# Graph attention layer followed by a feed-forward block and routed experts

A Trainium2 kernel in raw Bass, and a series of changes to it. Each change is traced through the code, then its result is given.

The kernel projects 3125 nodes in 25 tiles of 128, plans 416 edge steps in 26 batches of 16, runs those steps, merges the attention sums, and then applies a feed-forward block and routed experts. In `run_steps` the Pool queue gathers table rows into the three `rows` buffers. The tensor engine transposes scores and one-hot masks, looks up destination scores into `psD`, and sums messages into `psHome` and `psCarry`. The vector engine builds masks, run maxima, exponent arguments and messages, while the scalar engine evacuates PSUM and takes the exponentials. Counting semaphores order the engines, and `Chain` makes the vector engine wait for its own earlier results.

## The inputs

The reference program's inputs, by name, type and shape:

~~~text
x: float32 [3125, 256]
src: int32 [50000]
dst: int32 [50000]
L0_gnn_Wq: float32 [256, 256]
L0_gnn_bq: float32 [256]
L0_gnn_Wk: float32 [256, 256]
L0_gnn_bk: float32 [256]
L0_gnn_Wv: float32 [256, 256]
L0_gnn_bv: float32 [256]
L0_gnn_Wo: float32 [256, 256]
L0_gnn_bo: float32 [256]
L0_gnn_W1: float32 [256, 512]
L0_gnn_b1: float32 [512]
L0_gnn_W2: float32 [512, 256]
L0_gnn_b2: float32 [256]
L0_gnn_bn1_g: float32 [256]
L0_gnn_bn1_b: float32 [256]
L0_gnn_bn2_g: float32 [256]
L0_gnn_bn2_b: float32 [256]
L0_ffn_router_w1: float32 [256, 128]
L0_ffn_router_b1: float32 [128]
L0_ffn_router_w2: float32 [128, 6]
L0_ffn_router_b2: float32 [6]
L0_ffn_expert_w1: float32 [6, 256, 256]
L0_ffn_expert_b1: float32 [6, 256]
L0_ffn_expert_w2: float32 [6, 256, 256]
L0_ffn_expert_b2: float32 [6, 256]
L0_ffn_expert_w3: float32 [6, 256, 256]
L0_ffn_expert_b3: float32 [6, 256]
~~~

## The kernel

This version passes the check below. Parts that the changes do not touch are left out, as marked.

~~~python
from contextlib import ExitStack
import concourse.bass as bass
from concourse import mybir
F32 = mybir.dt.float32
BF16 = mybir.dt.bfloat16
I32 = mybir.dt.int32
ALU = mybir.AluOpType
ACT = mybir.ActivationFunctionType
X = mybir.AxisListType.X
P = 128
N = 3125
D = 256
DC = D // P
HEADS = 8
HD = D // HEADS
E = 50000
NT = -(-N // P)
NTAIL = N - (NT - 1) * P
ET = -(-E // P)
ETAIL = E - (ET - 1) * P
SB = 16
BATCHES = -(-(ET + NT - 1) // SB)
STEPS = BATCHES * SB
TC = 98
TCH = -(-ET // TC)
CP = STEPS // 4
CCH = STEPS // CP
ROW = D + HEADS
AGG = ROW + 2 * HEADS
HOME = ROW + HEADS
G = 4
NG = SB // G
PARTS = 3
RING = 3
BANKS = 3
BIG = 1e30
FAR = 65536.0
EPS = 1e-5
NEG_SLOPE = 0.2
NC = 448
NCH = -(-N // NC)
NCT = N - (NCH - 1) * NC
FF = 512
FC = FF // P
NEXP = 6
RH = 128
def bcast(ap, shape):
    return ap.to_broadcast(shape)
# ... lines 49 to 57 left out
class Alloc:
    def __init__(self, nc, ctx, phase):
        self.nc, self.ctx, self.phase = nc, ctx, phase
    def sb(self, name, shape, dt=F32):
        return self.ctx.enter_context(self.nc.sbuf_tensor(f"{self.phase}_{name}", shape, dt))
    def ps(self, name, shape, dt=F32):
        return self.ctx.enter_context(self.nc.psum_tensor(f"{self.phase}_{name}", shape, dt))
    def sem(self, name):
        return self.ctx.enter_context(self.nc.semaphore(f"{self.phase}_{name}"))
def apart(eng, passed):
    eng.sem_inc(passed, 1)
class Chain:
    def __init__(self, eng, sem):
        self.eng, self.sem, self.n = eng, sem, 0
    def link(self, ins):
        self.mark(ins)
        self.join()
    def mark(self, ins):
        ins.then_inc(self.sem, 1)
        self.n = self.n + 1
    def join(self):
        self.eng.wait_ge(self.sem, self.n)
def project_nodes(nc, a, io, keep):
# ... lines 81 to 112 left out
    def _(sp):
        xv = io["x"][0:(NT - 1) * P, :].rearrange("(j p) d -> p j d", p=P)
        for g in range(5):
            last = min(5 * g + 5, NT - 1)
            sp.dma_start(xN[:, 5 * g:last, :], xv[:, 5 * g:last, :]).then_inc(x_in[g], 16)
        sp.wait_ge(x_pad, 1)
        sp.dma_start(xN[0:NTAIL, NT - 1, :], io["x"][(NT - 1) * P:N, :]).then_inc(x_in[4], 16)
        def store_row(j, k):
            sp.wait_ge(row_ready, j + 1)
            sp.dma_start(io["table"][bass.ds(j * P, P), :], qkv[:, k, 2 * D:]).then_inc(row_out[k], 16)
        in_pairs(sp, NT, store_row)
        sp.wait_ge(row_out[0], 16 * ((NT + 1) // 2))
        sp.wait_ge(row_out[1], 16 * (NT // 2))
    @block.gpsimd
    def _(pool):
        nc.gpsimd.memset(ident[:], 0.0).then_inc(id0, 1)
        pool.wait_ge(id0, 1)
        nc.gpsimd.affine_select(out=ident[:], in_=ident[:], compare_op=ALU.not_equal, fill=1.0, base=0,
                                pattern=[[-1, P]], channel_multiplier=1).then_inc(id_ready, 1)
        def keep_xnT(j, k):
            pool.wait_ge(xnT_ready, j + 1)
            apart(pool, go)
            nc.gpsimd.tensor_copy(xnT[:, :, bass.ds(j * P, P)],
                                  xnT_ring[:, k, :].rearrange("p (c n) -> p c n", c=DC)).then_inc(xnT_kept, 1)
        in_pairs(pool, NT, keep_xnT)
    @block.scalar
    def _(act):
        for n, w in enumerate(("Wq", "Wk", "Wv")):
            act.dma_start(wqkv[:, :, n * D:(n + 1) * D], io[w].rearrange("(c p) n -> p c n", p=P)).then_inc(w_in, 16)
        for n, b in enumerate(("bq", "bk", "bv")):
            act.dma_start(bias[:, n * D:(n + 1) * D], io[b].partition_broadcast(P)).then_inc(w_in, 16)
        act.wait_ge(var_ready, 1)
        nc.scalar.activation(rstd_in[:], rstd[:], ACT.Sqrt).then_inc(std_ready, 1)
        def evacuate(j, k):
            act.wait_ge(xnT_done, j + 1)
            if not isinstance(j, int) or j >= 2:
                act.wait_ge(xnT_kept, j - 1)
                act.wait_ge(qkv_done, j - 1)
            nc.scalar.copy(xnT_ring[:, k, :], psT[k][:, 0:D]).then_inc(xnT_ready, 1)
        in_pairs(act, NT, evacuate)
    @block.vector
    def _(dve):
        c = Chain(dve, chain)
        nc.vector.memset(xN[:, NT - 1, :], 0.0).then_inc(x_pad, 1)
        c.mark(nc.vector.memset(sTab[:, NT, :], 0.0))
        for g in range(5):
            dve.wait_ge(x_in[g], 16 if g < 4 else 32)
            for j in range(5 * g, 5 * g + 5):
                c.mark(nc.vector.bn_stats(stats[:, j, :], xN[:, j, :]))
        c.join()
        for j in range(NT):
            c.mark(nc.vector.bn_aggr(meanvar[:, j, :], stats[:, j, :]))
        c.join()
        nc.vector.tensor_scalar(rstd[:], meanvar[:, :, 1], EPS, None, ALU.add).then_inc(var_ready, 1)
        dve.wait_ge(std_ready, 1)
        c.link(nc.vector.reciprocal(rstd[:], rstd_in[:]))
        dve.wait_ge(w_in, 96)
        base = c.n
        def normalize(j, k):
            if not isinstance(j, int) or j >= 2:
                dve.wait_ge(xnT_done, j - 1)
            nc.vector.tensor_scalar(xn[:, k, :], xN[:, bass.ds(j, 1), :].rearrange("p a d -> p (a d)"), meanvar[:, bass.ds(j, 1), 0],
                                    rstd[:, bass.ds(j, 1)], ALU.subtract, ALU.mult).then_inc(xn_ready, 1)
        def heads(j, k):
            c.n = base + 4 * j
            dve.wait_ge(qkv_done, j + 1)
            if not isinstance(j, int) or j >= 2:
                dve.wait_ge(row_out[k], (j - k) * 8)
            c.link(nc.vector.tensor_tensor(qkv[:, k, 0:3 * D], psQKV[k][:, 0:3 * D], bias[:], ALU.add))
            c.link(nc.vector.tensor_tensor(qk[:, k, :], qkv[:, k, 0:D], qkv[:, k, D:2 * D], ALU.mult))
            s = qkv[:, k, 3 * D:]
            c.link(nc.vector.tensor_reduce(s, qk[:, k, :].rearrange("p (h c) -> p h c", h=HEADS), X, ALU.add))
            c.link(nc.vector.tensor_scalar(s, s, float(HD) ** -0.5, None, ALU.mult))
            nc.vector.tensor_tensor(sTab[:, bass.ds(j, 1), :].rearrange("p a h -> p (a h)"), s, s, ALU.max).then_inc(row_ready, 1)
        normalize(0, 0)
        def step(j, k):
            if not isinstance(j, int) or j + 1 < NT:
                normalize(j + 1, 1 - k)
            heads(j, k)
        in_pairs(dve, NT, step)
    @block.tensor
    def _(pe):
        pe.wait_ge(id_ready, 1)
        pe.wait_ge(w_in, 96)
        def transpose(j, k):
            pe.wait_ge(xn_ready, j + 1)
            if not isinstance(j, int) or j >= 2:
                pe.wait_ge(xnT_ready, j - 1)
            for c in range(DC):
                last = nc.tensor.transpose(psT[k][:, c * P:(c + 1) * P], xn[:, k, c * P:(c + 1) * P], ident[:])
            last.then_inc(xnT_done, 1)
        def product(j, k):
            pe.wait_ge(xnT_ready, j + 1)
            if not isinstance(j, int) or j >= 2:
                pe.wait_ge(row_ready, j - 1)
            for lo, hi in ((0, 512), (512, 768)):
                for c in range(DC):
                    last = nc.tensor.matmul(psQKV[k][:, lo:hi], xnT_ring[:, k, c * P:(c + 1) * P],
                                            wqkv[:, c, lo:hi], start=(c == 0), stop=(c == DC - 1))
            last.then_inc(qkv_done, 1)
        transpose(0, 0)
        def step(j, k):
            if not isinstance(j, int) or j + 1 < NT:
                transpose(j + 1, 1 - k)
            product(j, k)
        in_pairs(pe, NT, step)
def plan_steps(nc, a, io, keep, plan):
# ... lines 220 to 266 left out
    LASTP = ET - 1 - (TCH - 1) * TC
    @block.sync
    def _(sp):
        sp.wait_ge(pads, 3)
        for name, t in (("src", srcI), ("dst", dstI)):
            full = (TCH - 1) * TC * P
            sp.dma_start(t[:, 0:TCH - 1, :], io[name][0:full].rearrange("(c t e) -> t c e", c=TCH - 1, e=P)).then_inc(idx_in, 16)
            sp.dma_start(t[0:LASTP, TCH - 1, :], io[name][full:full + LASTP * P].rearrange("(t e) -> t e", e=P)).then_inc(idx_in, 16)
            sp.dma_start(t[LASTP:LASTP + 1, TCH - 1, 0:ETAIL], io[name][full + LASTP * P:E].rearrange("(t e) -> t e", t=1)).then_inc(idx_in, 16)
        ends = io["dst"][0:(ET - 1) * P].rearrange("(t e) -> t e", e=P)[:, P - 1:P]
        with nc.allow_non_contiguous_dma(reason="one element of each tile"):
            for c in range(TCH):
                lo, hi = max(1, c * TC), min(ET, (c + 1) * TC)
                sp.dma_start(prevI[lo - c * TC:hi - c * TC, c:c + 1], ends[lo - 1:hi - 1, :]).then_inc(idx_in, 16)
    @block.gpsimd
    def _(pool):
        nc.gpsimd.iota(tileI[:], pattern=[[TC, TCH]], base=0, channel_multiplier=1).then_inc(iotas, 1)
        nc.gpsimd.iota(stepI[:], pattern=[[1, STEPS]], base=0, channel_multiplier=0).then_inc(iotas, 1)
        nc.gpsimd.iota(iotaI[:], pattern=[[1, P]], base=0, channel_multiplier=0).then_inc(iotas, 1)
        nc.gpsimd.memset(eyeT[:], 0.0).then_inc(iotas, 1)
        pool.wait_ge(iotas, 4)
        nc.gpsimd.affine_select(out=eyeT[:], in_=eyeT[:], compare_op=ALU.not_equal, fill=1.0, base=0,
                                pattern=[[1, SB], [-1, SB]], channel_multiplier=0).then_inc(iotas, 1)
    def copy_back(act, b):
        act.wait_ge(dT_done, b + 1)
        if b >= 2:
            act.wait_ge(edge_ready, b - 1)
        nc.scalar.copy(dstTs[:, b % 2, :], psDT[b % 2][:, 0:P]).then_inc(dT_copied, 1)
    @block.scalar
    def _(act):
        act.wait_ge(dst_ready, 1)
        for b in range(BATCHES):
            k = b % 2
            if b >= 2:
                act.wait_ge(dT_done, b - 1)
            nc.scalar.copy(dstB[:, k, :, :], bcast(dst[:, b * SB:(b + 1) * SB].unsqueeze(2), [P, SB, HEADS])).then_inc(dstB_ready, 1)
            if b:
                copy_back(act, b - 1)
        copy_back(act, BATCHES - 1)
    @block.vector
    def _(dve):
# ... lines 308 to 329 left out
        for k in range(TCH):
            nc.vector.tensor_scalar(started[:, k, :], bound[0:TC, :], firstKey[:, k:k + 1], None, ALU.is_gt).then_inc(key_ready, 1)
        dve.wait_ge(counted, 1)
        c.link(nc.vector.tensor_scalar(tp[:], psCount[:, 0:STEPS], -1.0, 0.0, ALU.add, ALU.max))
        for k in range(TCH):
            c.mark(nc.vector.tensor_scalar(sel[:, k, :], tp[0:TC, :], tileF[:, k:k + 1], None, ALU.is_equal))
        c.join()
        nc.vector.tensor_tensor(wp[:], stepF[:], tp[:], ALU.subtract).then_inc(sel_ready, 1)
        dve.wait_ge(sel_ready, 1)
        c.mark(nc.vector.tensor_copy(plan["windowI"][:], wp[0:1, :]))
# ... lines 340 to 360 left out
        for b in range(BATCHES):
# ... lines 362 to 364 left out
            c.mark(nc.vector.tensor_scalar(plan["edgeBack"][:, b, P - 1:0:-1], t1[:, 0:P - 1], -BIG, None, ALU.mult))
            nc.vector.tensor_scalar(plan["edge"][:, b, 1:P], t1[:, 0:P - 1], -BIG, None, ALU.mult).then_inc(edge_ready, 1)
            dve.wait_ge(edge_ready, b + 1)
    @block.tensor
    def _(pe):
        pe.wait_ge(key_ready, TCH)
        for k in range(TCH):
            last = nc.tensor.matmul(psCount[:, 0:STEPS], ones[:], started[:, k, :], start=(k == 0), stop=(k == TCH - 1))
        last.then_inc(counted, 1)
        pe.wait_ge(sel_ready, 1)
        for n, rows in enumerate((srcF[:], dstF[:, :, 0:P], dstF[:, :, 1:P + 1], prevB[:], firstB[:])):
            for k in range(TCH):
                last = nc.tensor.matmul(psSel[n][:, 0:STEPS], rows[:, k, :], sel[:, k, :], start=(k == 0), stop=(k == TCH - 1))
            last.then_inc(selected, 1)
        for b in range(BATCHES):
            pe.wait_ge(dstB_ready, b + 1)
            if b >= 2:
                pe.wait_ge(dT_copied, b - 1)
            nc.tensor.transpose(psDT[b % 2][:, 0:P], dstB[:, b % 2, :, :].rearrange("p s h -> p (s h)"), ident[:]).then_inc(dT_done, 1)
def load_dense_weights(nc, sp, sem, io, wts):
    for name, key in (("Wo", "wo"), ("W1", "w1"), ("W2", "w2"), ("router_w1", "rw1")):
        sp.dma_start(wts[key][:], io[name].rearrange("(c p) n -> p c n", p=P)).then_inc(sem, 16)
    sp.dma_start(wts["rw2"][:], io["router_w2"]).then_inc(sem, 16)
    sp.dma_start(wts["rb2"][:], io["router_b2"].partition_broadcast(P)).then_inc(sem, 16)
    sp.dma_start(wts["eb3"][:], io["expert_b3"]).then_inc(sem, 16)
    with nc.allow_non_contiguous_dma(reason="columns of biases"):
        for name, key in (("bo", "bo"), ("b1", "b1"), ("b2", "b2"), ("bn1_g", "g1"), ("bn1_b", "c1"), ("bn2_g", "g2"), ("bn2_b", "c2")):
            sp.dma_start(wts[key][:], io[name].rearrange("(c p) -> p c", p=P)).then_inc(sem, 16)
        sp.dma_start(wts["rb1"][:], io["router_b1"].rearrange("(p c) -> p c", c=1)).then_inc(sem, 16)
        for name, key in (("expert_b1", "eb1"), ("expert_b2", "eb2")):
            for e in range(NEXP):
                sp.dma_start(wts[key][:, e, :], io[name][e, :].rearrange("(c p) -> p c", p=P)).then_inc(sem, 16)
def run_steps(nc, a, io, keep, plan, home, wts):
    ident, sTab = keep["ident"], keep["sTab"]
    rows = [a.sb(f"rows{i}", [P, SB, AGG]) for i in range(RING)]
    srcS = a.sb("src_slots", [P, RING, SB], I32)
    hot16 = a.sb("hot16", [P, NG, G, P], BF16)
    hotT = a.sb("hotT", [P, 2, G, P], BF16)
    sParts = a.sb("s_parts", [P, NT + 1, PARTS, HEADS], BF16)
    sRest = a.sb("s_rest", [P, NT + 1, HEADS])
    hotHome = a.sb("hotHome", [P, 2, G, P])
    carryEye = a.sb("carryEye", [P, RING, SB, SB])
    ss = a.sb("ss", [P, SB, HEADS])
    ssT = a.sb("ssT", [P, P])
    sd = a.sb("sd", [P, SB, HEADS])
    fwd = a.sb("fwd", [P, P])
    bwd = a.sb("bwd", [P, P])
    runT = a.sb("runT", [P, P])
    al = a.sb("al", [P, SB, HEADS])
    am = a.sb("am", [P, SB, HEADS])
    at = a.sb("at", [P, SB, HEADS])
    ar = a.sb("ar", [P, SB, HEADS])
    carrySb = a.sb("carrySb", [SB, RING, AGG])
    ident16 = a.sb("ident16", [P, P], BF16)
    psHot = [a.ps(f"psHot{i}", [P, G, P], BF16) for i in range(2)]
    psS = a.ps("psS", [P, P])
    psM = psS[:].rearrange("p (s h) -> p s h", h=HEADS)
    psD = a.ps("psD", [P, SB, PARTS * HEADS])
    psHome = [a.ps(f"psHome{i}", [P, 512]) for i in range(BANKS)]
    psCarry = a.ps("psCarry", [P, 512])
    gathered = [[a.sem(f"gathered{i}_{g}") for g in range(NG)] for i in range(RING)]
    weights_in = a.sem("weights_in")
    slots_ready = a.sem("slots_ready")
    go = a.sem("pool_passed")
    start = a.sem("start")
    hot_ready = a.sem("hot_ready")
    hotT_done = a.sem("hotT_done")
# ... lines 432 to 450 left out
    def past(b, first=1):
        return not isinstance(b, int) or b >= first
    def more(b, n):
        return not isinstance(b, int) or b + n < BATCHES
    def in_rounds(eng, body):
# ... lines 456 to 460 left out
        for b in range(BATCHES // RING * RING, BATCHES):
            body(b, b % RING, b // RING)
    def windows(engine, b, g):
        _, w = nc.values_load_multi_w_load_instructions(
            plan["windowI"][0:1, bass.ds(b * SB + g * G, G)], engines=[engine], min_val=0, max_val=NT,
            skip_runtime_bounds_check_because="a step minus its tile is a window")
        return w
    @block.gpsimd
    def _(pool):
        def batch(b, k, r):
            if past(b, RING):
                pool.wait_ge(agg_done, b * SB - RING * SB + G)
                apart(pool, go)
            nc.gpsimd.tensor_copy(srcS[:, k, :], plan["srcI"][:, bass.ds(b * SB, SB)]).then_inc(slots_ready, 1)
            pool.wait_ge(slots_ready, b + 1)
            apart(pool, go)
            for s in range(SB):
                if past(b, RING) and s and s % G == 0:
                    pool.wait_ge(agg_done, b * SB - RING * SB + s + G)
                    apart(pool, go)
                pool.indirect_dma_start(rows[k][:, s, 0:ROW], None, io["table"],
                                        bass.IndirectOffsetOnAxis(srcS[:, k, s:s + 1], 0)).then_inc(gathered[k][s // G], 16)
        in_rounds(pool, batch)
    @block.sync
    def _(sp):
        load_dense_weights(nc, sp, weights_in, io, wts)
        def store_carry(b, k, r):
            sp.wait_ge(carry_copied, b + 1)
            sp.dma_start(io["carries"][bass.ds(b * SB, SB), :], carrySb[:, k, :]).then_inc(carry_out[k], 16)
        in_rounds(sp, store_carry)
        for k in range(RING):
            sp.wait_ge(carry_out[k], 16 * len(range(k, BATCHES, RING)))
        sp.wait_ge(weights_in, 16 * (15 + 2 * NEXP))
    @block.scalar
    def _(act):
        def copy_scores(x, k, r):
            for g in range(NG):
                act.wait_ge(gathered[k][g], r * (16 * G) + 16 * G)
            if past(x):
                act.wait_ge(arg_ready, x)
            nc.scalar.copy(ss[:], rows[k][:, :, D:ROW]).then_inc(ss_ready, 1)
        def copy_scores_T(x):
            act.wait_ge(ssT_done, x + 1)
            nc.scalar.copy(ssT[:], psS[:]).then_inc(ssT_ready, 1)
        def copy_hot(x, g):
            act.wait_ge(hotT_done, x * NG + g + 1)
            if past(x) or g >= 2:
                act.wait_ge(sd_done, x * NG + g - 1)
            nc.scalar.copy(hotT[:, g % 2, :, :], psHot[g % 2][:]).then_inc(hotT_ready, 1)
        def exponent(x, k):
            act.wait_ge(arg_ready, x + 1)
            nc.scalar.activation(rows[k][:, :, D:ROW], ar[:], ACT.Exp).then_inc(exp_ready, 1)
        def prepare(x, k, r):
            copy_hot(x, 0)
            copy_hot(x, 1)
            copy_scores(x, k, r)
            copy_scores_T(x)
            copy_hot(x, 2)
            copy_hot(x, 3)
            exponent(x, k)
        def batch(b, k, r):
            if more(b, 1):
                prepare(b + 1, (k + 1) % RING, r + (k + 1) // RING)
            act.wait_ge(agg_done, b * SB + SB)
            if past(b, RING):
                act.wait_ge(carry_out[k], r * 16)
            nc.scalar.copy(carrySb[:, k, :], psCarry[0:SB, 0:AGG]).then_inc(carry_copied, 1)
        prepare(0, 0, 0)
        in_rounds(act, batch)
    LINKS = 8
    @block.vector
    def _(dve):
        c = Chain(dve, chain)
        nc.vector.tensor_copy(ident16[:], ident[:]).then_inc(start, 1)
        c.mark(nc.vector.memset(home[:], 0.0))
        c.link(nc.vector.tensor_copy(sParts[:, :, 0, :], sTab[:]))
        c.link(nc.vector.tensor_tensor(sRest[:], sTab[:], sParts[:, :, 0, :], ALU.subtract))
        c.link(nc.vector.tensor_copy(sParts[:, :, 1, :], sRest[:]))
        c.link(nc.vector.tensor_tensor(sRest[:], sRest[:], sParts[:, :, 1, :], ALU.subtract))
        nc.vector.tensor_copy(sParts[:, :, 2, :], sRest[:]).then_inc(start, 1)
        base = c.n
        def add_home(b, k, s, w):
            n = b * SB + s
            dve.wait_ge(home_done, n + 1)
            if past(b) or s:
                dve.wait_ge(home_added, n)
            h = home[:, bass.ds(w, 1), :].rearrange("p a d -> p (a d)")
            nc.vector.tensor_tensor(h, h, psHome[(k * SB + s) % BANKS][:, 0:HOME], ALU.add).then_inc(home_added, 1)
        def one_hot(x, g):
            if past(x):
                dve.wait_ge(hotT_done, x * NG + g + 1 - NG)
            nc.vector.tensor_tensor(hot16[:, g, :, :], bcast(plan["iota16"][:].unsqueeze(1), [P, G, P]),
                                    bcast(plan["rel16"][:, bass.ds(x * SB + g * G, G)].unsqueeze(2), [P, G, P]),
                                    ALU.is_equal).then_inc(hot_ready, 1)
        def run_maxima(x):
            c.n = base + x * LINKS
            dve.wait_ge(ssT_ready, x + 1)
            edge = plan["edge"][:, bass.ds(x, 1), :].rearrange("p a e -> p (a e)")
            back = plan["edgeBack"][:, bass.ds(x, 1), :].rearrange("p a e -> p (a e)")
            c.mark(nc.vector.tensor_tensor_scan(fwd[:], edge, ssT[:], -BIG, ALU.add, ALU.max))
            c.link(nc.vector.tensor_tensor_scan(bwd[:, ::-1], back, ssT[:, ::-1], -BIG, ALU.add, ALU.max))
            if past(x):
                dve.wait_ge(run_done, x)
            nc.vector.tensor_tensor(runT[:], fwd[:], bwd[:], ALU.max).then_inc(runT_ready, 1)
        def dst_scores(x):
            dve.wait_ge(sd_done, x * NG + NG)
            nc.vector.tensor_reduce(sd[:], psD[:].rearrange("p s (t h) -> p s h t", t=PARTS), X, ALU.add).then_inc(sd_ready, 1)
        def edge_scores(x):
            c.n = base + x * LINKS + 2
            dve.wait_ge(sd_ready, x + 1)
            dve.wait_ge(ss_ready, x + 1)
            if past(x):
                dve.wait_ge(exp_ready, x)
            c.mark(nc.vector.tensor_tensor(at[:], ss[:], sd[:], ALU.add))
            dve.wait_ge(run_done, x + 1)
            c.mark(nc.vector.tensor_tensor(am[:], psM, sd[:], ALU.add))
        def leaky_scores(x, k):
            c.n = base + x * LINKS + 4
            c.join()
            c.mark(nc.vector.scalar_tensor_tensor(al[:], at[:], NEG_SLOPE, at[:], ALU.mult, ALU.max))
            c.mark(nc.vector.scalar_tensor_tensor(am[:], am[:], NEG_SLOPE, am[:], ALU.mult, ALU.max))
            last = bcast(plan["isLast"][:, bass.ds(x * SB, SB)].unsqueeze(2), [P, SB, HEADS])
            c.mark(nc.vector.tensor_tensor(rows[k][:, :, ROW:ROW + HEADS], psM, last, ALU.mult))
            c.mark(nc.vector.tensor_tensor(rows[k][:, :, ROW + HEADS:], sd[:], last, ALU.mult))
        def exponents(x):
            c.n = base + x * LINKS + 8
            c.join()
            nc.vector.tensor_tensor(ar[:], al[:], am[:], ALU.subtract).then_inc(arg_ready, 1)
        def carry_masks(x, k):
            nc.vector.tensor_tensor(carryEye[:, k, :, :], plan["eye"][:],
                                    bcast(plan["isCarry"][:, bass.ds(x * SB, SB)].unsqueeze(2), [P, SB, SB]),
                                    ALU.mult).then_inc(eye_ready, 1)
        def home_one_hot(b, g):
            if past(b) or g >= 2:
                dve.wait_ge(agg_done, b * SB + g * G - G)
            nc.vector.tensor_tensor(hotHome[:, g % 2, :, :], bcast(plan["iota"][:].unsqueeze(1), [P, G, P]),
                                    bcast(plan["relHome"][:, bass.ds(b * SB + g * G, G)].unsqueeze(2), [P, G, P]),
                                    ALU.is_equal).then_inc(msg_ready, 1)
        def messages(b, k, g):
            if g == 0:
                dve.wait_ge(exp_ready, b + 1)
            v = rows[k][:, g * G:g * G + G, 0:D].rearrange("p s (h c) -> p s h c", h=HEADS)
            ex = bcast(rows[k][:, g * G:g * G + G, D:ROW].unsqueeze(3), [P, G, HEADS, HD])
            nc.vector.tensor_tensor(v, v, ex, ALU.mult).then_inc(msg_ready, 1)
        def batch(b, k, r):
            x, kx = b + 1, (k + 1) % RING
            w = windows(mybir.EngineType.DVE, b, 0)
            home_one_hot(b, 1)
            add_home(b, k, 0, w[0])
            messages(b, k, 1)
            add_home(b, k, 1, w[1])
            if more(b, 1):
                one_hot(x, 2)
            add_home(b, k, 2, w[2])
            if more(b, 1):
                one_hot(x, 3)
            add_home(b, k, 3, w[3])
            home_one_hot(b, 2)
            w = windows(mybir.EngineType.DVE, b, 1)
            add_home(b, k, 4, w[0])
            messages(b, k, 2)
            add_home(b, k, 5, w[1])
            if more(b, 1):
                run_maxima(x)
            add_home(b, k, 6, w[2])
            home_one_hot(b, 3)
            w2 = windows(mybir.EngineType.DVE, b, 2)
            add_home(b, k, 7, w[3])
            add_home(b, k, 8, w2[0])
            messages(b, k, 3)
            add_home(b, k, 9, w2[1])
            if more(b, 1):
                dst_scores(x)
            add_home(b, k, 10, w2[2])
            if more(b, 1):
                edge_scores(x)
            add_home(b, k, 11, w2[3])
            if more(b, 1):
                leaky_scores(x, kx)
            w = windows(mybir.EngineType.DVE, b, 3)
            add_home(b, k, 12, w[0])
            if more(b, 1):
                exponents(x)
                carry_masks(x, kx)
                home_one_hot(x, 0)
            add_home(b, k, 13, w[1])
            if more(b, 1):
                messages(x, kx, 0)
            add_home(b, k, 14, w[2])
            if more(b, 2):
                one_hot(b + 2, 0)
            add_home(b, k, 15, w[3])
            if more(b, 2):
                one_hot(b + 2, 1)
        for g in range(NG):
            one_hot(0, g)
        run_maxima(0)
        dst_scores(0)
        edge_scores(0)
        leaky_scores(0, 0)
        exponents(0)
        assert c.n == base + LINKS
        carry_masks(0, 0)
        home_one_hot(0, 0)
        messages(0, 0, 0)
        one_hot(1, 0)
        one_hot(1, 1)
        in_rounds(dve, batch)
    @block.tensor
    def _(pe):
        def transpose_scores(x):
            pe.wait_ge(ss_ready, x + 1)
            if past(x):
                pe.wait_ge(arg_ready, x)
            nc.tensor.transpose(psS[:], ss[:].rearrange("p s h -> p (s h)"), ident[:]).then_inc(ssT_done, 1)
        def transpose_hot(x, g):
            pe.wait_ge(hot_ready, x * NG + g + 1)
            if past(x) or g >= 2:
                pe.wait_ge(hotT_ready, x * NG + g - 1)
            for s in range(G):
                last = nc.tensor.transpose(psHot[g % 2][:, s, :], hot16[:, g, s, :], ident16[:])
            last.then_inc(hotT_done, 1)
        def look_up(x, g):
            w = windows(mybir.EngineType.PE, x, g)
            pe.wait_ge(hotT_ready, x * NG + g + 1)
            if g == 0 and past(x):
                pe.wait_ge(sd_ready, x)
            for s in range(g * G, g * G + G):
                last = nc.tensor.matmul(psD[:, s, :], hotT[:, g % 2, s % G, :],
                                        sParts[:, bass.ds(w[s % G], 1), :, :].rearrange("p a t h -> p (a t h)"), start=True, stop=True)
            last.then_inc(sd_done, 1)
        def transpose_back(x):
            pe.wait_ge(runT_ready, x + 1)
            nc.tensor.transpose(psS[:], runT[:], ident[:]).then_inc(run_done, 1)
        def sum_steps(b, k, first, last):
            if first % G == 0:
                pe.wait_ge(msg_ready, b * NG * 2 + first // G * 2 + 2)
            for s in range(first, last):
                n = b * SB + s
                if past(b) or s >= BANKS:
                    pe.wait_ge(home_added, n + 1 - BANKS)
                nc.tensor.matmul(psHome[(k * SB + s) % BANKS][:, 0:AGG], hotHome[:, s // G % 2, s % G, :], rows[k][:, s, :],
                                 start=True, stop=True).then_inc(home_done, 1)
                if s == 0:
                    pe.wait_ge(eye_ready, b + 1)
                    if past(b):
                        pe.wait_ge(carry_copied, b)
                nc.tensor.matmul(psCarry[0:SB, 0:AGG], carryEye[:, k, s, :], rows[k][:, s, :],
                                 start=(s == 0), stop=(s == SB - 1)).then_inc(agg_done, 1)
        def batch(b, k, r):
            x = b + 1
            if not more(b, 1):
                for g in range(NG):
                    sum_steps(b, k, g * G, g * G + G)
                return
            sum_steps(b, k, 0, 2)
            transpose_hot(x, 0)
            transpose_hot(x, 1)
            sum_steps(b, k, 2, 4)
            transpose_scores(x)
            look_up(x, 0)
            transpose_hot(x, 2)
            sum_steps(b, k, 4, 6)
            look_up(x, 1)
            transpose_hot(x, 3)
            sum_steps(b, k, 6, 8)
            look_up(x, 2)
            sum_steps(b, k, 8, 10)
            look_up(x, 3)
            transpose_back(x)
            sum_steps(b, k, 10, 12)
            sum_steps(b, k, 12, 16)
        pe.wait_ge(start, 2)
        transpose_hot(0, 0)
        transpose_hot(0, 1)
        transpose_scores(0)
        look_up(0, 0)
        transpose_hot(0, 2)
        look_up(0, 1)
        transpose_hot(0, 3)
        look_up(0, 2)
        look_up(0, 3)
        transpose_back(0)
        in_rounds(pe, batch)
MC = 4
W = MC * P
CHUNKS = -(-NT // MC)
LASTT = NT - (CHUNKS - 1) * MC
LASTN = N - (CHUNKS - 1) * W
# ... lines 750 to 757 left out
def later(m, first):
    return not isinstance(m, int) or m >= first
def merge_attention(nc, a, io, keep, home, target, wts):
# ... lines 761 to 826 left out
    def _(sp):
        sp.dma_start(cr[:], io["carries"].rearrange("(c p) n -> p c n", p=CP)).then_inc(loads, 16)
        sp.dma_start(vself[:], io["table"].rearrange("(j p) n -> p j n", p=P)[:, :, 0:D]).then_inc(v_in, 16)
    @block.gpsimd
    def _(pool):
        nc.gpsimd.iota(startI[:], pattern=[[P, NT]], base=0, channel_multiplier=0).then_inc(iotas, 1)
        nc.gpsimd.iota(iotaI[:], pattern=[[1, P]], base=0, channel_multiplier=0).then_inc(iotas, 1)
        pool.wait_ge(v_in, 16)
        pool.wait_ge(scales_ready, 3)
        def self_part(m, k, tiles, nodes):
            if later(m, 2):
                pool.wait_ge(attn_ready, m - 1)
            apart(pool, go)
            nc.gpsimd.tensor_tensor(selfp[:, k, 0:tiles, :].rearrange("p j (h c) -> p j h c", h=HEADS),
                                    vself[:, bass.ds(m * MC, tiles), :].rearrange("p j (h c) -> p j h c", h=HEADS),
                                    bcast(ex[2][:, bass.ds(m * MC, tiles), :].unsqueeze(3), [P, tiles, HEADS, HD]),
                                    ALU.mult).then_inc(self_ready, 1)
        in_chunks(pool, self_part)
    @block.scalar
    def _(act):
        act.wait_ge(cT_done, 1)
        nc.scalar.copy(mT[:], psA[0:HEADS, 0:STEPS]).then_inc(cT_ready, 1)
        act.wait_ge(carg_ready, 1)
        nc.scalar.activation(c3[:], c4[:], ACT.Exp).then_inc(cexp_ready, 1)
        def keep_sum(j, k):
            act.wait_ge(sum_done, j + 1)
            apart(act, go)
            nc.scalar.copy(merged[:, bass.ds(j, 1), :].rearrange("p a d -> p (a d)"), psC[k][:, 0:HOME]).then_inc(sum_kept, 1)
        in_pairs(act, NT, keep_sum)
        act.wait_ge(arg_ready, 3)
        for n in range(3):
            nc.scalar.activation(ex[n][:], al[n][:], ACT.Exp).then_inc(exp_ready, 1)
        def evacuate(m, k, tiles, nodes):
            for c in range(DC):
                act.wait_ge(aT_done, m * DC + c + 1)
                if later(m, 2) and c == 0:
                    act.wait_ge(proj_done, m * DC - DC)
                nc.scalar.copy(attnT[:, k, c, 0:tiles * P], psT[c][:, 0:tiles * P]).then_inc(aT_ready, 1)
        in_chunks(act, evacuate)
    @block.tensor
# ... lines 867 to 905 left out
    def _(dve):
# ... lines 907 to 920 left out
        c.link(nc.vector.tensor_tensor_scan(bwd[:, ::-1], back[:], mT[:, ::-1], -BIG, ALU.add, ALU.max))
        nc.vector.tensor_tensor(run[:], fwd[:], bwd[:], ALU.max).then_inc(run_ready, 1)
        dve.wait_ge(back_done, 1)
        dve.wait_ge(loads, 16)
# ... lines 925 to 934 left out
        c.link(nc.vector.tensor_tensor(cmax, crun, bcast(lastP[:].unsqueeze(2), [CP, CCH, HEADS]), ALU.mult))
        nc.vector.tensor_tensor(c4[:], c3[:], c4[:], ALU.subtract).then_inc(carg_ready, 1)
        dve.wait_ge(cexp_ready, 1)
        v = cr[:, :, 0:D].rearrange("p s (h c) -> p s h c", h=HEADS)
        nc.vector.tensor_tensor(v, v, bcast(c3[:].unsqueeze(3), [CP, CCH, HEADS, HD]), ALU.mult).then_inc(rows_ready, 1)
        nc.vector.tensor_tensor(cr[:, :, D:ROW], cr[:, :, D:ROW], c3[:], ALU.mult).then_inc(rows_ready, 1)
        def one_hot(j, k):
            if not isinstance(j, int) or j >= 2:
# ... lines 943 to 958 left out
        for n in range(3):
            nc.vector.tensor_tensor(al[n][:], al[n][:], mx[:], ALU.subtract).then_inc(arg_ready, 1)
        dve.wait_ge(exp_ready, 3)
        c.mark(nc.vector.tensor_tensor(den[:], home[:, 0:NT, D:ROW], ex[0][:], ALU.mult))
# ... lines 963 to 970 left out
        LINKS = 3 + DC
# ... lines 972 to 995 left out
        in_chunks(dve, both)
def batch_norm_scale(nc, c, dve, act_sems, stats, norm, gain, shift):
    var_ready, std_ready = act_sems
    for o in range(DC):
        c.mark(nc.vector.bn_aggr(norm["mv"][:, o, :], stats[:, o, :, :]))
    c.join()
    nc.vector.tensor_scalar(norm["var"][:], norm["mv"][:, :, 1], EPS, None, ALU.add).then_inc(var_ready, 1)
    dve.wait_ge(std_ready, 1)
    c.link(nc.vector.reciprocal(norm["var"][:], norm["std"][:]))
    c.link(nc.vector.tensor_tensor(norm["scale"][:], norm["var"][:], gain, ALU.mult))
    c.link(nc.vector.tensor_tensor(norm["var"][:], norm["mv"][:, :, 0], norm["scale"][:], ALU.mult))
    c.link(nc.vector.tensor_tensor(norm["shift"][:], shift, norm["var"][:], ALU.subtract))
def feed_forward(nc, a, io, keep, wts):
# ... lines 1009 to 1028 left out
    def _(sp):
        sp.dma_start(wts["xN"][:, 0:NT - 1, :], io["x"][0:(NT - 1) * P, :].rearrange("(j p) d -> p j d", p=P)).then_inc(loads, 16)
        for name, key in (("expert_w1", "ew1"), ("expert_w2", "ew2"), ("expert_w3", "ew3")):
            sp.dma_start(wts[key][:], io[name].rearrange("e (c p) n -> p e c n", p=P)).then_inc(loads, 16)
        sp.wait_ge(tail_zero, 1)
        sp.dma_start(wts["xN"][0:NTAIL, NT - 1, :], io["x"][(NT - 1) * P:N, :]).then_inc(loads, 16)
        sp.wait_ge(loads, 80)
    @block.gpsimd
    def _(pool):
        nc.gpsimd.memset(wts["xN"][:, NT - 1, :], 0.0).then_inc(tail_zero, 1)
    @block.scalar
    def _(act):
        act.wait_ge(var_ready, 1)
        nc.scalar.activation(norm["std"][:], norm["var"][:], ACT.Sqrt).then_inc(std_ready, 1)
        def relu(m, k, tiles, nodes):
            for f in range(FC):
                act.wait_ge(ff_done, m * FC + f + 1)
                if later(m, 2) and f == 0:
                    act.wait_ge(y_done, m * DC - DC)
                nc.scalar.activation(hidden[:, k, f, 0:nodes], psF[f][:, 0:nodes], ACT.Relu,
                                     bias=wts["b1"][:, f:f + 1]).then_inc(relu_done, 1)
        in_chunks(act, relu)
    @block.tensor
    def _(pe):
        def up(m, k, tiles, nodes):
            pe.wait_ge(h_ready, m + 1)
            for f in range(FC):
                if later(m, 1):
                    pe.wait_ge(relu_done, m * FC + f + 1 - FC)
                for c in range(DC):
                    last = nc.tensor.matmul(psF[f][:, 0:nodes], wts["w1"][:, c, f * P:(f + 1) * P],
                                            xnT[:, c, bass.ds(m * W, nodes)], start=(c == 0), stop=(c == DC - 1))
                last.then_inc(ff_done, 1)
        def down(m, k, tiles, nodes):
            for o in range(DC):
                if later(m, 2):
                    pe.wait_ge(y_added, m * DC + o + 1 - 2 * DC)
                for f in range(FC):
                    if o == 0:
                        pe.wait_ge(relu_done, m * FC + f + 1)
                    last = nc.tensor.matmul(psY[2 * k + o][:, 0:nodes], wts["w2"][:, f, o * P:(o + 1) * P],
                                            hidden[:, k, f, 0:nodes], start=(f == 0), stop=(f == FC - 1))
                last.then_inc(y_done, 1)
        def chunk(m, k, tiles, nodes):
            up(m, k, tiles, nodes)
            down(m, k, tiles, nodes)
        in_chunks(pe, chunk)
    @block.vector
    def _(dve):
        c = Chain(dve, chain)
        batch_norm_scale(nc, c, dve, (var_ready, std_ready), wts["stats1"], norm, wts["g1"][:], wts["c1"][:])
        base = c.n
        def normalize(m, k, tiles, nodes):
            for o in range(DC):
                h = xnT[:, o, bass.ds(m * W, nodes)]
                last = nc.vector.tensor_scalar(h, h, norm["scale"][:, o:o + 1], norm["shift"][:, o:o + 1], ALU.mult, ALU.add)
            last.then_inc(h_ready, 1)
        in_chunks(dve, normalize)
        def add(m, k, tiles, nodes):
            for o in range(DC):
                dve.wait_ge(y_done, m * DC + o + 1)
                h = xnT[:, o, bass.ds(m * W, nodes)]
                nc.vector.scalar_tensor_tensor(h, psY[2 * k + o][:, 0:nodes], wts["b2"][:, o:o + 1], h, ALU.add, ALU.add).then_inc(y_added, 1)
                dve.wait_ge(y_added, m * DC + o + 1)
                apart(dve, passed)
                last = nc.vector.bn_stats(wts["stats2"][:, o, bass.ds(m, 1), :].rearrange("p a s -> p (a s)"), h)
        in_chunks(dve, add)
def route_and_mix(nc, a, io, keep, wts):
# ... lines 1097 to 1160 left out
    HALVES = MC // 2
    STORES = NEXP + 1
# ... lines 1163 to 1165 left out
    def _(sp):
        def store(m, k, tiles, nodes):
            if tiles == MC:
                sp.wait_ge(e_added, (m + 1) * STORES * HALVES)
                sp.dma_start(io["out"][bass.ds(m * W, W), :].rearrange("(j p) d -> p j d", p=P), xN[:, bass.ds(m * MC, MC), :]).then_inc(out_done, 16)
            else:
                sp.wait_ge(e_added, (CHUNKS - 1) * STORES * HALVES + STORES * halves(tiles))
                sp.dma_start(io["out"][m * W:N, :], xN[0:nodes, m * MC, :]).then_inc(out_done, 16)
        in_chunks(sp, store)
        sp.wait_ge(out_done, 16 * CHUNKS)
    @block.gpsimd
    def _(pool):
        nc.gpsimd.iota(iotaI[:], pattern=[[1, NEXP]], base=0, channel_multiplier=0).then_inc(iotas, 1)
    def in_order(eng, body, prologue):
# ... lines 1180 to 1315 left out
    def _(dve):
# ... lines 1317 to 1322 left out
        NORM_LINKS = HALVES + 2 * MC + 1
        GATE_LINKS = 9 + 4 * MC
        LINKS = NORM_LINKS + GATE_LINKS
# ... lines 1326 to 1358 left out
        def softmax(x, k, tiles, nodes):
            c.n = base + x * LINKS + (NORM_LINKS if tiles == MC else halves(tiles) + 2 * tiles + 1)
            dve.wait_ge(l_done, x + 1)
            L = lg[:, 0:tiles, 0:NEXP]
# ... lines 1363 to 1420 left out
def build(nc, io):
    with ExitStack() as ctx:
        a = Alloc(nc, ctx, "all")
        io["table"] = nc.dram_tensor("node_table", [NT * P, ROW], F32, kind="Internal").ap()
        io["carries"] = nc.dram_tensor("carries", [STEPS, AGG], F32, kind="Internal").ap()
# ... lines 1426 to 1458 left out
_GNN = ["Wq", "bq", "Wk", "bk", "Wv", "bv", "Wo", "bo", "W1", "b1", "W2", "b2", "bn1_g", "bn1_b", "bn2_g", "bn2_b"]
_FFN = ["router_w1", "router_b1", "router_w2", "router_b2", "expert_w1", "expert_b1", "expert_w2", "expert_b2",
        "expert_w3", "expert_b3"]
_INS = {"x": "x", "src": "src", "dst": "dst"} | {f"L0_gnn_{n}": n for n in _GNN} | {f"L0_ffn_{n}": n for n in _FFN}
def kernel(**inputs):
# ... lines 1464 to 1469 left out
    for name, short in _INS.items():
        a = _np.ascontiguousarray(inputs[name])
        arrays[f"in_{name}_dram"] = a
        io[short] = nc.dram_tensor(f"in_{name}_dram", a.shape, _mybir.dt.from_np(a.dtype), kind="ExternalInput").ap()
    io["out"] = nc.dram_tensor("out_0_dram", (N, D), _mybir.dt.float32, kind="ExternalOutput").ap()
# ... lines 1475 to 1478 left out
~~~

## The check

Each version is built for the chip and then run in the instruction-level simulator with its race detector on. The run must end, and the outputs must be finite and agree with the reference within bounds. A version can fail by a data race (a PSUM bank conflict among them), a semaphore race, a deadlock, NaN or inf, wrong values, a read of memory that it has not written, or a refusal by the build. The simulator fills memory that was never written with NaN and refuses most reads of bytes that still belong to an earlier tile.

## Change 1, to the kernel above

~~~diff
--- before.py
+++ after.py
@@ -30,7 +30,6 @@
 HOME = ROW + HEADS
 G = 4
 NG = SB // G
-PARTS = 3
 RING = 3
 BANKS = 3
 BIG = 1e30
@@ -399,9 +398,7 @@
     rows = [a.sb(f"rows{i}", [P, SB, AGG]) for i in range(RING)]
     srcS = a.sb("src_slots", [P, RING, SB], I32)
     hot16 = a.sb("hot16", [P, NG, G, P], BF16)
-    hotT = a.sb("hotT", [P, 2, G, P], BF16)
-    sParts = a.sb("s_parts", [P, NT + 1, PARTS, HEADS], BF16)
-    sRest = a.sb("s_rest", [P, NT + 1, HEADS])
+    hotT = a.sb("hotT", [P, 2, G, P])
     hotHome = a.sb("hotHome", [P, 2, G, P])
     carryEye = a.sb("carryEye", [P, RING, SB, SB])
     ss = a.sb("ss", [P, SB, HEADS])
@@ -419,7 +416,7 @@
     psHot = [a.ps(f"psHot{i}", [P, G, P], BF16) for i in range(2)]
     psS = a.ps("psS", [P, P])
     psM = psS[:].rearrange("p (s h) -> p s h", h=HEADS)
-    psD = a.ps("psD", [P, SB, PARTS * HEADS])
+    psD = a.ps("psD", [P, SB, HEADS])
     psHome = [a.ps(f"psHome{i}", [P, 512]) for i in range(BANKS)]
     psCarry = a.ps("psCarry", [P, 512])
     gathered = [[a.sem(f"gathered{i}_{g}") for g in range(NG)] for i in range(RING)]
@@ -507,6 +504,9 @@
             if past(x) or g >= 2:
                 act.wait_ge(sd_done, x * NG + g - 1)
             nc.scalar.copy(hotT[:, g % 2, :, :], psHot[g % 2][:]).then_inc(hotT_ready, 1)
+        def copy_sd(x):
+            act.wait_ge(sd_done, x * NG + NG)
+            nc.scalar.copy(sd[:], psD[:]).then_inc(sd_ready, 1)
         def exponent(x, k):
             act.wait_ge(arg_ready, x + 1)
             nc.scalar.activation(rows[k][:, :, D:ROW], ar[:], ACT.Exp).then_inc(exp_ready, 1)
@@ -517,6 +517,7 @@
             copy_scores_T(x)
             copy_hot(x, 2)
             copy_hot(x, 3)
+            copy_sd(x)
             exponent(x, k)
         def batch(b, k, r):
             if more(b, 1):
@@ -532,12 +533,7 @@
     def _(dve):
         c = Chain(dve, chain)
         nc.vector.tensor_copy(ident16[:], ident[:]).then_inc(start, 1)
-        c.mark(nc.vector.memset(home[:], 0.0))
-        c.link(nc.vector.tensor_copy(sParts[:, :, 0, :], sTab[:]))
-        c.link(nc.vector.tensor_tensor(sRest[:], sTab[:], sParts[:, :, 0, :], ALU.subtract))
-        c.link(nc.vector.tensor_copy(sParts[:, :, 1, :], sRest[:]))
-        c.link(nc.vector.tensor_tensor(sRest[:], sRest[:], sParts[:, :, 1, :], ALU.subtract))
-        nc.vector.tensor_copy(sParts[:, :, 2, :], sRest[:]).then_inc(start, 1)
+        c.link(nc.vector.memset(home[:], 0.0))
         base = c.n
         def add_home(b, k, s, w):
             n = b * SB + s
@@ -562,29 +558,20 @@
             if past(x):
                 dve.wait_ge(run_done, x)
             nc.vector.tensor_tensor(runT[:], fwd[:], bwd[:], ALU.max).then_inc(runT_ready, 1)
-        def dst_scores(x):
-            dve.wait_ge(sd_done, x * NG + NG)
-            nc.vector.tensor_reduce(sd[:], psD[:].rearrange("p s (t h) -> p s h t", t=PARTS), X, ALU.add).then_inc(sd_ready, 1)
-        def edge_scores(x):
+        def exponents(x, k):
             c.n = base + x * LINKS + 2
             dve.wait_ge(sd_ready, x + 1)
             dve.wait_ge(ss_ready, x + 1)
             if past(x):
                 dve.wait_ge(exp_ready, x)
-            c.mark(nc.vector.tensor_tensor(at[:], ss[:], sd[:], ALU.add))
+            c.link(nc.vector.tensor_tensor(at[:], ss[:], sd[:], ALU.add))
             dve.wait_ge(run_done, x + 1)
-            c.mark(nc.vector.tensor_tensor(am[:], psM, sd[:], ALU.add))
-        def leaky_scores(x, k):
-            c.n = base + x * LINKS + 4
-            c.join()
             c.mark(nc.vector.scalar_tensor_tensor(al[:], at[:], NEG_SLOPE, at[:], ALU.mult, ALU.max))
-            c.mark(nc.vector.scalar_tensor_tensor(am[:], am[:], NEG_SLOPE, am[:], ALU.mult, ALU.max))
+            c.link(nc.vector.tensor_tensor(am[:], psM, sd[:], ALU.add))
+            c.link(nc.vector.scalar_tensor_tensor(am[:], am[:], NEG_SLOPE, am[:], ALU.mult, ALU.max))
             last = bcast(plan["isLast"][:, bass.ds(x * SB, SB)].unsqueeze(2), [P, SB, HEADS])
             c.mark(nc.vector.tensor_tensor(rows[k][:, :, ROW:ROW + HEADS], psM, last, ALU.mult))
-            c.mark(nc.vector.tensor_tensor(rows[k][:, :, ROW + HEADS:], sd[:], last, ALU.mult))
-        def exponents(x):
-            c.n = base + x * LINKS + 8
-            c.join()
+            c.link(nc.vector.tensor_tensor(rows[k][:, :, ROW + HEADS:], sd[:], last, ALU.mult))
             nc.vector.tensor_tensor(ar[:], al[:], am[:], ALU.subtract).then_inc(arg_ready, 1)
         def carry_masks(x, k):
             nc.vector.tensor_tensor(carryEye[:, k, :, :], plan["eye"][:],
@@ -626,22 +613,16 @@
             home_one_hot(b, 3)
             w2 = windows(mybir.EngineType.DVE, b, 2)
             add_home(b, k, 7, w[3])
-            add_home(b, k, 8, w2[0])
             messages(b, k, 3)
-            add_home(b, k, 9, w2[1])
+            for s in range(G):
+                add_home(b, k, 8 + s, w2[s])
             if more(b, 1):
-                dst_scores(x)
-            add_home(b, k, 10, w2[2])
+                exponents(x, kx)
+            w = windows(mybir.EngineType.DVE, b, 3)
             if more(b, 1):
-                edge_scores(x)
-            add_home(b, k, 11, w2[3])
-            if more(b, 1):
-                leaky_scores(x, kx)
-            w = windows(mybir.EngineType.DVE, b, 3)
+                carry_masks(x, kx)
             add_home(b, k, 12, w[0])
             if more(b, 1):
-                exponents(x)
-                carry_masks(x, kx)
                 home_one_hot(x, 0)
             add_home(b, k, 13, w[1])
             if more(b, 1):
@@ -655,10 +636,7 @@
         for g in range(NG):
             one_hot(0, g)
         run_maxima(0)
-        dst_scores(0)
-        edge_scores(0)
-        leaky_scores(0, 0)
-        exponents(0)
+        exponents(0, 0)
         assert c.n == base + LINKS
         carry_masks(0, 0)
         home_one_hot(0, 0)
@@ -687,7 +665,7 @@
                 pe.wait_ge(sd_ready, x)
             for s in range(g * G, g * G + G):
                 last = nc.tensor.matmul(psD[:, s, :], hotT[:, g % 2, s % G, :],
-                                        sParts[:, bass.ds(w[s % G], 1), :, :].rearrange("p a t h -> p (a t h)"), start=True, stop=True)
+                                        sTab[:, bass.ds(w[s % G], 1), :].rearrange("p a h -> p (a h)"), start=True, stop=True)
             last.then_inc(sd_done, 1)
         def transpose_back(x):
             pe.wait_ge(runT_ready, x + 1)
~~~

The change replaces the three-part BF16 lookup through `sParts` by an F32 lookup in `sTab`, has the scalar engine copy `psD` into `sd` through `copy_sd`, and merges the score functions into `exponents`. Two things are to be checked: whether `sd` is overwritten only after the previous batch's reads of it, and whether the increments of `start` reach the value that the tensor engine waits for.

`copy_sd(x)` writes `sd` on the scalar engine. The readers in batch x-1 are the instructions into `at`, `am` and `rows[k][:, :, ROW + HEADS:]` of `exponents`. The last of them is a `c.link`, the eighth of the batch's 8 links, so all three have finished before the subtraction into `ar` is issued. That subtraction increments `arg_ready`. `exponent` of batch x-1 waits for it, and the scalar engine reaches `copy_sd(x)` only after that wait. `sd` is not overwritten early.

The vector block of the kernel adds to `start` twice, outside the batch loop: on the copy into `ident16` and on the copy into `sParts[:, :, 2, :]`. The diff deletes the second, so `start` ends at 1. `pe.wait_ge(start, 2)` is unchanged and never opens.

`transpose_hot(0, 0)` is therefore not issued and `hotT_done` stays 0. The scalar engine stops in `copy_hot(0, 0)`, which wants 1, ahead of `copy_scores_T(0)`. `ssT_ready` stays 0, and the vector engine stops in `run_maxima(0)` after four `one_hot` calls. The sync queue waits for `carry_copied` at 1. All of them stand still: a deadlock.

Verdict: it deadlocks.

Result: the version deadlocked.

~~~text
DeadlockException: Deadlock detected!
simulate(): machine quiescent with 10 timeline(s) still parked — deadlock:
  The program has branches, so an instruction said to be still to come may never run.
  Core 0: PE is stuck at I-3988 (EventSemaphore, just before kernel.py:659): steps_start (Sem149) is 1 and must be >= 2. Everything found on this core that adds to it has run; DVE I-1850 (TensorCopy, kernel.py:535) is the last in program order.
  Core 0: SP is stuck at I-1507 (DMACopy, kernel.py:486): steps_carry_copied (Sem167) is 0 and must be >= 1. ACT I-1607 (TensorCopy, kernel.py:528) would add 1, but comes 27 instructions after I-1562, where ACT is stuck; 7 more instructions would add to it.
[cut]
~~~

## Change 2, to the kernel above

~~~diff
--- before.py
+++ after.py
@@ -713,11 +713,11 @@
                 for g in range(NG):
                     sum_steps(b, k, g * G, g * G + G)
                 return
-            sum_steps(b, k, 0, 2)
             transpose_hot(x, 0)
             transpose_hot(x, 1)
+            sum_steps(b, k, 0, 2)
+            transpose_scores(x)
             sum_steps(b, k, 2, 4)
-            transpose_scores(x)
             look_up(x, 0)
             transpose_hot(x, 2)
             sum_steps(b, k, 4, 6)
@@ -730,7 +730,7 @@
             transpose_back(x)
             sum_steps(b, k, 10, 12)
             sum_steps(b, k, 12, 16)
-        pe.wait_ge(start, 2)
+        pe.wait_ge(start, 1)
         transpose_hot(0, 0)
         transpose_hot(0, 1)
         transpose_scores(0)
~~~

The change moves the first two `transpose_hot` calls and `transpose_scores` earlier among the `sum_steps` calls of a batch, and lowers the tensor engine's opening wait on `start` from 2 to 1. Two things are to be checked: whether the waits in `transpose_hot` and `transpose_scores` can be met at their new places, and whether all of `sParts` is ordered before the reads in `look_up`.

`transpose_hot(x, 1)`, with x = b + 1, waits for `hot_ready` at 4x + 2 and `hotT_ready` at 4x. The vector engine issues `one_hot(x, 1)` at the end of its batch b-1, or in the prologue for x = 1, after `add_home` of step 15, which needs the tensor engine only through its batch b-1. The fourth `copy_hot` of x-1 needs transposes and lookups of that same batch. `transpose_scores(x)` waits for `ss_ready`, hence for `copy_hot(x, 0)` and `copy_hot(x, 1)`, whose transposes now stand before it. The gathers behind `copy_scores(x)` need `agg_done` only through batch b-2, and `arg_ready` at x comes from the vector engine's batch b-1. No wait points forward.

`start` at 1 covers `ident16`. Parts 0 and 1 of `sParts` are joined by `c.link` before part 2 is issued, and `one_hot(0, 0)` and `one_hot(0, 1)` follow it. `look_up(0, 0)` stands after `transpose_hot(0, 1)`, which waits for `hot_ready` at 2. `one_hot(0, 1)` is issued behind part 2 on the vector engine, whose queue is strict FIFO, so its increment, which fires at its completion, covers part 2 as well. `sParts` is complete before the lookup.

Verdict: it passes the check.

Result: the version passed the check.

## Change 3, on top of change 2

~~~diff
--- before.py
+++ after.py
@@ -30,7 +30,6 @@
 HOME = ROW + HEADS
 G = 4
 NG = SB // G
-PARTS = 3
 RING = 3
 BANKS = 3
 BIG = 1e30
@@ -399,9 +398,7 @@
     rows = [a.sb(f"rows{i}", [P, SB, AGG]) for i in range(RING)]
     srcS = a.sb("src_slots", [P, RING, SB], I32)
     hot16 = a.sb("hot16", [P, NG, G, P], BF16)
-    hotT = a.sb("hotT", [P, 2, G, P], BF16)
-    sParts = a.sb("s_parts", [P, NT + 1, PARTS, HEADS], BF16)
-    sRest = a.sb("s_rest", [P, NT + 1, HEADS])
+    hotT = a.sb("hotT", [P, 2, G, P])
     hotHome = a.sb("hotHome", [P, 2, G, P])
     carryEye = a.sb("carryEye", [P, RING, SB, SB])
     ss = a.sb("ss", [P, SB, HEADS])
@@ -419,7 +416,7 @@
     psHot = [a.ps(f"psHot{i}", [P, G, P], BF16) for i in range(2)]
     psS = a.ps("psS", [P, P])
     psM = psS[:].rearrange("p (s h) -> p s h", h=HEADS)
-    psD = a.ps("psD", [P, SB, PARTS * HEADS])
+    psD = a.ps("psD", [P, SB, HEADS])
     psHome = [a.ps(f"psHome{i}", [P, 512]) for i in range(BANKS)]
     psCarry = a.ps("psCarry", [P, 512])
     gathered = [[a.sem(f"gathered{i}_{g}") for g in range(NG)] for i in range(RING)]
@@ -507,6 +504,9 @@
             if past(x) or g >= 2:
                 act.wait_ge(sd_done, x * NG + g - 1)
             nc.scalar.copy(hotT[:, g % 2, :, :], psHot[g % 2][:]).then_inc(hotT_ready, 1)
+        def copy_sd(x):
+            act.wait_ge(sd_done, x * NG + NG)
+            nc.scalar.copy(sd[:], psD[:]).then_inc(sd_ready, 1)
         def exponent(x, k):
             act.wait_ge(arg_ready, x + 1)
             nc.scalar.activation(rows[k][:, :, D:ROW], ar[:], ACT.Exp).then_inc(exp_ready, 1)
@@ -517,6 +517,7 @@
             copy_scores_T(x)
             copy_hot(x, 2)
             copy_hot(x, 3)
+            copy_sd(x)
             exponent(x, k)
         def batch(b, k, r):
             if more(b, 1):
@@ -532,12 +533,7 @@
     def _(dve):
         c = Chain(dve, chain)
         nc.vector.tensor_copy(ident16[:], ident[:]).then_inc(start, 1)
-        c.mark(nc.vector.memset(home[:], 0.0))
-        c.link(nc.vector.tensor_copy(sParts[:, :, 0, :], sTab[:]))
-        c.link(nc.vector.tensor_tensor(sRest[:], sTab[:], sParts[:, :, 0, :], ALU.subtract))
-        c.link(nc.vector.tensor_copy(sParts[:, :, 1, :], sRest[:]))
-        c.link(nc.vector.tensor_tensor(sRest[:], sRest[:], sParts[:, :, 1, :], ALU.subtract))
-        nc.vector.tensor_copy(sParts[:, :, 2, :], sRest[:]).then_inc(start, 1)
+        c.link(nc.vector.memset(home[:], 0.0))
         base = c.n
         def add_home(b, k, s, w):
             n = b * SB + s
@@ -562,29 +558,20 @@
             if past(x):
                 dve.wait_ge(run_done, x)
             nc.vector.tensor_tensor(runT[:], fwd[:], bwd[:], ALU.max).then_inc(runT_ready, 1)
-        def dst_scores(x):
-            dve.wait_ge(sd_done, x * NG + NG)
-            nc.vector.tensor_reduce(sd[:], psD[:].rearrange("p s (t h) -> p s h t", t=PARTS), X, ALU.add).then_inc(sd_ready, 1)
-        def edge_scores(x):
+        def exponents(x, k):
             c.n = base + x * LINKS + 2
             dve.wait_ge(sd_ready, x + 1)
             dve.wait_ge(ss_ready, x + 1)
             if past(x):
                 dve.wait_ge(exp_ready, x)
-            c.mark(nc.vector.tensor_tensor(at[:], ss[:], sd[:], ALU.add))
+            c.link(nc.vector.tensor_tensor(at[:], ss[:], sd[:], ALU.add))
             dve.wait_ge(run_done, x + 1)
-            c.mark(nc.vector.tensor_tensor(am[:], psM, sd[:], ALU.add))
-        def leaky_scores(x, k):
-            c.n = base + x * LINKS + 4
-            c.join()
             c.mark(nc.vector.scalar_tensor_tensor(al[:], at[:], NEG_SLOPE, at[:], ALU.mult, ALU.max))
-            c.mark(nc.vector.scalar_tensor_tensor(am[:], am[:], NEG_SLOPE, am[:], ALU.mult, ALU.max))
+            c.link(nc.vector.tensor_tensor(am[:], psM, sd[:], ALU.add))
+            c.link(nc.vector.scalar_tensor_tensor(am[:], am[:], NEG_SLOPE, am[:], ALU.mult, ALU.max))
             last = bcast(plan["isLast"][:, bass.ds(x * SB, SB)].unsqueeze(2), [P, SB, HEADS])
             c.mark(nc.vector.tensor_tensor(rows[k][:, :, ROW:ROW + HEADS], psM, last, ALU.mult))
-            c.mark(nc.vector.tensor_tensor(rows[k][:, :, ROW + HEADS:], sd[:], last, ALU.mult))
-        def exponents(x):
-            c.n = base + x * LINKS + 8
-            c.join()
+            c.link(nc.vector.tensor_tensor(rows[k][:, :, ROW + HEADS:], sd[:], last, ALU.mult))
             nc.vector.tensor_tensor(ar[:], al[:], am[:], ALU.subtract).then_inc(arg_ready, 1)
         def carry_masks(x, k):
             nc.vector.tensor_tensor(carryEye[:, k, :, :], plan["eye"][:],
@@ -626,22 +613,16 @@
             home_one_hot(b, 3)
             w2 = windows(mybir.EngineType.DVE, b, 2)
             add_home(b, k, 7, w[3])
-            add_home(b, k, 8, w2[0])
             messages(b, k, 3)
-            add_home(b, k, 9, w2[1])
+            for s in range(G):
+                add_home(b, k, 8 + s, w2[s])
             if more(b, 1):
-                dst_scores(x)
-            add_home(b, k, 10, w2[2])
+                exponents(x, kx)
+            w = windows(mybir.EngineType.DVE, b, 3)
             if more(b, 1):
-                edge_scores(x)
-            add_home(b, k, 11, w2[3])
-            if more(b, 1):
-                leaky_scores(x, kx)
-            w = windows(mybir.EngineType.DVE, b, 3)
+                carry_masks(x, kx)
             add_home(b, k, 12, w[0])
             if more(b, 1):
-                exponents(x)
-                carry_masks(x, kx)
                 home_one_hot(x, 0)
             add_home(b, k, 13, w[1])
             if more(b, 1):
@@ -655,10 +636,7 @@
         for g in range(NG):
             one_hot(0, g)
         run_maxima(0)
-        dst_scores(0)
-        edge_scores(0)
-        leaky_scores(0, 0)
-        exponents(0)
+        exponents(0, 0)
         assert c.n == base + LINKS
         carry_masks(0, 0)
         home_one_hot(0, 0)
@@ -687,7 +665,7 @@
                 pe.wait_ge(sd_ready, x)
             for s in range(g * G, g * G + G):
                 last = nc.tensor.matmul(psD[:, s, :], hotT[:, g % 2, s % G, :],
-                                        sParts[:, bass.ds(w[s % G], 1), :, :].rearrange("p a t h -> p (a t h)"), start=True, stop=True)
+                                        sTab[:, bass.ds(w[s % G], 1), :].rearrange("p a h -> p (a h)"), start=True, stop=True)
             last.then_inc(sd_done, 1)
         def transpose_back(x):
             pe.wait_ge(runT_ready, x + 1)
~~~

The change replaces the three-part BF16 lookup through `sParts` by an F32 lookup in `sTab`, moves the evacuation of `psD` into `sd` to `copy_sd` on the scalar engine, and merges the score functions into `exponents`. Two things are to be checked: whether `copy_sd` writes `sd` only after its earlier readers finish, and whether the links in `exponents` order every dependent step and sum to `LINKS`.

`copy_sd(x)` follows `exponent` of batch x-1 on the scalar engine, which waits for `arg_ready` at x. That increment sits on the subtraction into `ar`, issued after the link behind the last read of `sd`, so the old readers are done. `sd_done` at 4x + 4 covers all four lookups, whose `copy_hot` calls stand earlier in `prepare`. `look_up` of x+1 waits for `sd_ready` at x+1 before rewriting `psD`.

`run_maxima` uses links 1 and 2. `exponents` restarts at `base + x * LINKS + 2` and adds `at` 3, `al` 4, `am` 5, `am` 6, and two writes to `rows`, 7 and 8, which equals `LINKS`. The link on `at` precedes `al`, the link at 5 precedes the in-place `am`, and the link at 8 precedes `ar`. `psM` is read after `run_done` at x+1.

One hot row of 0 and 1 in F32 `hotT` selects one F32 row of `sTab`, and 16 × 8 values take 512 bytes of a 2 KiB bank. `start` receives its one increment from `ident16`, which meets the wait for 1.

Verdict: it passes the check.

Result: the version passed the check.
